# Softmax denominators summed on the Vector engine in a shared accumulator, with four ones-matmuls per query chunk

A Trainium2 kernel in raw Bass, reviewed for correctness before it was run.

## The reference

~~~python
import numpy as np
import jax
import jax.numpy as jnp
def _softmax(x, axis=-1):
    return jax.nn.softmax(x, axis=axis)
def _gelu(x):
    return jax.nn.gelu(x, approximate=True)
def _silu(x):
    return jax.nn.silu(x)
def _sigmoid(x):
    return jax.nn.sigmoid(x)
def _layernorm(x, axis=-1, eps=1e-05):
    m = jnp.mean(x, axis=axis, keepdims=True)
    v = jnp.var(x, axis=axis, keepdims=True)
    return (x - m) / jnp.sqrt(v + eps)
def _scatter_add(tgt, idx, src, axis=0):
    return tgt.at[idx].add(src)
def _segment_sum(src, seg, n):
    return jax.ops.segment_sum(src, seg, n)
kernel_name = 'mk_prb_d2_jaxref_r4_923ec0'
def setup_inputs(seed: int=0):
    np.random.seed(seed)
    _w = jnp.asarray
    def _L0_attn_setup():
        import jax, jax.numpy as jnp
        import numpy as np
        B, T, D, H = (2, 512, 512, 16)
        DH = D // H
        ROPE_BASE = 10000.0
        def _rope(x, cos, sin):
            x0 = x[..., 0::2]
            x1 = x[..., 1::2]
            r0 = cos * x0 - sin * x1
            r1 = sin * x0 + cos * x1
            return jnp.stack((r0, r1), axis=-1).reshape(x.shape)
        key = jax.random.key(seed)
        ks = jax.random.split(key, 5)
        s = D ** (-0.5)
        return {'X': jax.random.normal(ks[0], (B, T, D), dtype=jnp.float32), 'Wq': jax.random.normal(ks[1], (D, D), dtype=jnp.float32) * s, 'Wk': jax.random.normal(ks[2], (D, D), dtype=jnp.float32) * s, 'Wv': jax.random.normal(ks[3], (D, D), dtype=jnp.float32) * s, 'Wo': jax.random.normal(ks[4], (D, D), dtype=jnp.float32) * s}
    _L0_attn_in = _L0_attn_setup()
    def _L0_ffn_setup():
        import jax, jax.numpy as jnp
        import numpy as np
        DIM_IN = 512
        DIM_HIDDEN = 2048
        key = jax.random.key(seed)
        k_x, k_g, k_u, k_d = jax.random.split(key, 4)
        s_in = 1.0 / np.sqrt(DIM_IN)
        s_hid = 1.0 / np.sqrt(DIM_HIDDEN)
        x = jax.random.normal(k_x, (4, 512, DIM_IN), dtype=jnp.float32)
        w_gate = jax.random.uniform(k_g, (DIM_HIDDEN, DIM_IN), jnp.float32, -s_in, s_in)
        w_up = jax.random.uniform(k_u, (DIM_HIDDEN, DIM_IN), jnp.float32, -s_in, s_in)
        w_down = jax.random.uniform(k_d, (DIM_IN, DIM_HIDDEN), jnp.float32, -s_hid, s_hid)
        return {'x': x, 'w_gate': w_gate, 'w_up': w_up, 'w_down': w_down}
    _L0_ffn_in = _L0_ffn_setup()
    def _L1_attn_setup():
        import jax, jax.numpy as jnp
        import numpy as np
        D_MODEL = 512
        N_HEADS = 16
        HEAD_DIM = D_MODEL // N_HEADS
        BATCH = 2
        SEQ = 512
        def apply_rope(x):
            b, h, t, d = x.shape
            half = d // 2
            pos = jnp.arange(t, dtype=x.dtype)[:, None]
            inv_freq = 1.0 / 10000.0 ** (jnp.arange(half, dtype=x.dtype) / half)
            angles = pos * inv_freq[None, :]
            sin = jnp.sin(angles)[None, None]
            cos = jnp.cos(angles)[None, None]
            x1, x2 = (x[..., :half], x[..., half:])
            return jnp.concatenate([x1 * cos - x2 * sin, x1 * sin + x2 * cos], axis=-1)
        key = jax.random.key(seed)
        ks = jax.random.split(key, 5)
        scale = 1.0 / np.sqrt(D_MODEL)
        x = jax.random.normal(ks[0], (BATCH, SEQ, D_MODEL), dtype=jnp.float32)
        Wq = jax.random.normal(ks[1], (D_MODEL, D_MODEL), dtype=jnp.float32) * scale
        Wk = jax.random.normal(ks[2], (D_MODEL, D_MODEL), dtype=jnp.float32) * scale
        Wv = jax.random.normal(ks[3], (D_MODEL, D_MODEL), dtype=jnp.float32) * scale
        Wo = jax.random.normal(ks[4], (D_MODEL, D_MODEL), dtype=jnp.float32) * scale
        return {'x': x, 'Wq': Wq, 'Wk': Wk, 'Wv': Wv, 'Wo': Wo}
    _L1_attn_in = _L1_attn_setup()
    def _L1_ffn_setup():
        import jax, jax.numpy as jnp
        import numpy as np
        HIDDEN = 512
        INTER = 1408
        B, S = (2, 512)
        def _ternary(key, shape):
            return jax.random.randint(key, shape, -1, 2).astype(jnp.float32)
        key = jax.random.key(seed)
        ks = jax.random.split(key, 7)
        x = jax.random.normal(ks[0], (B, S, HIDDEN), dtype=jnp.float32)
        gate_w = _ternary(ks[1], (INTER, HIDDEN))
        up_w = _ternary(ks[2], (INTER, HIDDEN))
        down_w = _ternary(ks[3], (HIDDEN, INTER))
        gate_s = jax.random.uniform(ks[4], (INTER,), minval=0.01, maxval=0.1, dtype=jnp.float32)
        up_s = jax.random.uniform(ks[5], (INTER,), minval=0.01, maxval=0.1, dtype=jnp.float32)
        down_s = jax.random.uniform(ks[6], (HIDDEN,), minval=0.01, maxval=0.1, dtype=jnp.float32)
        return {'x': x, 'gate_w': gate_w, 'up_w': up_w, 'down_w': down_w, 'gate_s': gate_s, 'up_s': up_s, 'down_s': down_s}
    _L1_ffn_in = _L1_ffn_setup()
    _d = {'L0_attn_X': _L0_attn_in['X'], 'L0_attn_Wq': _L0_attn_in['Wq'], 'L0_attn_Wk': _L0_attn_in['Wk'], 'L0_attn_Wv': _L0_attn_in['Wv'], 'L0_attn_Wo': _L0_attn_in['Wo'], 'L0_ffn_w_gate': _L0_ffn_in['w_gate'], 'L0_ffn_w_up': _L0_ffn_in['w_up'], 'L0_ffn_w_down': _L0_ffn_in['w_down'], 'L1_attn_Wq': _L1_attn_in['Wq'], 'L1_attn_Wk': _L1_attn_in['Wk'], 'L1_attn_Wv': _L1_attn_in['Wv'], 'L1_attn_Wo': _L1_attn_in['Wo'], 'L1_ffn_gate_w': _L1_ffn_in['gate_w'], 'L1_ffn_up_w': _L1_ffn_in['up_w'], 'L1_ffn_down_w': _L1_ffn_in['down_w'], 'L1_ffn_gate_s': _L1_ffn_in['gate_s'], 'L1_ffn_up_s': _L1_ffn_in['up_s'], 'L1_ffn_down_s': _L1_ffn_in['down_s']}
    _x0 = _d['L0_attn_X']
    _d['L0_attn_X'] = jax.random.normal(jax.random.fold_in(jax.random.key(seed), 1), (2, 1024, 512), dtype=_x0.dtype)
    del _x0
    return _d
def reference(L0_attn_X, L0_attn_Wq, L0_attn_Wk, L0_attn_Wv, L0_attn_Wo, L0_ffn_w_gate, L0_ffn_w_up, L0_ffn_w_down, L1_attn_Wq, L1_attn_Wk, L1_attn_Wv, L1_attn_Wo, L1_ffn_gate_w, L1_ffn_up_w, L1_ffn_down_w, L1_ffn_gate_s, L1_ffn_up_s, L1_ffn_down_s):
    def _L0_attn_ref(X, Wq, Wk, Wv, Wo):
        import jax, jax.numpy as jnp
        import numpy as np
        B, T, D, H = (2, 512, 512, 16)
        DH = D // H
        ROPE_BASE = 10000.0
        def _rope(x, cos, sin):
            x0 = x[..., 0::2]
            x1 = x[..., 1::2]
            r0 = cos * x0 - sin * x1
            r1 = sin * x0 + cos * x1
            return jnp.stack((r0, r1), axis=-1).reshape(x.shape)
        b, t, d = X.shape
        Q = X @ Wq.T
        K = X @ Wk.T
        V = X @ Wv.T
        Qh = Q.reshape(b, t, H, DH).transpose(0, 2, 1, 3)
        Kh = K.reshape(b, t, H, DH).transpose(0, 2, 1, 3)
        Vh = V.reshape(b, t, H, DH).transpose(0, 2, 1, 3)
        theta = ROPE_BASE ** (-2.0 * jnp.arange(DH // 2, dtype=jnp.float32) / DH)
        angles = jnp.arange(t, dtype=jnp.float32)[:, None] * theta[None, :]
        cos = jnp.cos(angles).astype(X.dtype)
        sin = jnp.sin(angles).astype(X.dtype)
        Qr = _rope(Qh, cos, sin)
        Kr = _rope(Kh, cos, sin)
        scores = jnp.einsum('bhqd,bhkd->bhqk', Qr, Kr) * DH ** (-0.5)
        causal = jnp.triu(jnp.ones((t, t), dtype=bool), 1)
        scores = jnp.where(causal, jnp.finfo(scores.dtype).min, scores)
        pattern = jax.nn.softmax(scores, axis=-1)
        heads = jnp.einsum('bhqk,bhkd->bqhd', pattern, Vh).reshape(b, t, d)
        return heads @ Wo.T
    def _L0_ffn_ref(x, w_gate, w_up, w_down):
        import jax, jax.numpy as jnp
        import numpy as np
        DIM_IN = 512
        DIM_HIDDEN = 2048
        gate = jnp.einsum('bsd,hd->bsh', x, w_gate)
        up = jnp.einsum('bsd,hd->bsh', x, w_up)
        gated = jax.nn.silu(gate) * up
        return jnp.einsum('bsh,dh->bsd', gated, w_down)
    def _L1_attn_ref(x, Wq, Wk, Wv, Wo):
        import jax, jax.numpy as jnp
        import numpy as np
        D_MODEL = 512
        N_HEADS = 16
        HEAD_DIM = D_MODEL // N_HEADS
        BATCH = 2
        SEQ = 512
        def apply_rope(x):
            b, h, t, d = x.shape
            half = d // 2
            pos = jnp.arange(t, dtype=x.dtype)[:, None]
            inv_freq = 1.0 / 10000.0 ** (jnp.arange(half, dtype=x.dtype) / half)
            angles = pos * inv_freq[None, :]
            sin = jnp.sin(angles)[None, None]
            cos = jnp.cos(angles)[None, None]
            x1, x2 = (x[..., :half], x[..., half:])
            return jnp.concatenate([x1 * cos - x2 * sin, x1 * sin + x2 * cos], axis=-1)
        b, t, _ = x.shape
        def proj(W):
            y = jnp.einsum('btd,ed->bte', x, W)
            return y.reshape(b, t, N_HEADS, HEAD_DIM).transpose(0, 2, 1, 3)
        q = apply_rope(proj(Wq))
        k = apply_rope(proj(Wk))
        v = proj(Wv)
        scores = jnp.einsum('bhqd,bhkd->bhqk', q, k) / np.sqrt(HEAD_DIM)
        causal = jnp.tril(jnp.ones((t, t), dtype=bool))
        scores = jnp.where(causal[None, None], scores, -jnp.inf)
        attn = jax.nn.softmax(scores, axis=-1)
        out = jnp.einsum('bhqk,bhkd->bhqd', attn, v)
        out = out.transpose(0, 2, 1, 3).reshape(b, t, D_MODEL)
        return jnp.einsum('btd,ed->bte', out, Wo)
    def _L1_ffn_ref(x, gate_w, up_w, down_w, gate_s, up_s, down_s):
        import jax, jax.numpy as jnp
        import numpy as np
        HIDDEN = 512
        INTER = 1408
        B, S = (2, 512)
        def _ternary(key, shape):
            return jax.random.randint(key, shape, -1, 2).astype(jnp.float32)
        b, s, h = x.shape
        xf = x.reshape(b * s, h)
        g = jnp.einsum('th,ih->ti', xf, gate_w) * gate_s
        u = jnp.einsum('th,ih->ti', xf, up_w) * up_s
        hdn = jax.nn.silu(g) * u
        out = jnp.einsum('ti,hi->th', hdn, down_w) * down_s
        return out.reshape(b, s, -1)
    x = L0_attn_X
    xn = _layernorm(x, axis=-1)
    x = x + _L0_attn_ref(xn, L0_attn_Wq, L0_attn_Wk, L0_attn_Wv, L0_attn_Wo) + _L0_ffn_ref(xn, L0_ffn_w_gate, L0_ffn_w_up, L0_ffn_w_down)
    xn = _layernorm(x, axis=-1)
    x = x + _L1_attn_ref(xn, L1_attn_Wq, L1_attn_Wk, L1_attn_Wv, L1_attn_Wo) + _L1_ffn_ref(xn, L1_ffn_gate_w, L1_ffn_up_w, L1_ffn_down_w, L1_ffn_gate_s, L1_ffn_up_s, L1_ffn_down_s)
    return x
_drawn_inputs = setup_inputs
def setup_inputs(seed=0):
    import zlib
    import numpy as np
    out = dict(_drawn_inputs(seed))
    spreads = {}
    factors = {}
    for name, (base, spread) in spreads.items():
        noise = np.random.default_rng([zlib.crc32(name.encode()), seed]).standard_normal(out[name].shape)
        drawn = base * np.exp(spread * noise) if base else spread * noise
        out[name] = jnp.asarray(drawn.astype(out[name].dtype))
    for name, factor in factors.items():
        out[name] = (out[name] * factor).astype(out[name].dtype)
    return out
~~~

## The kernel before

This version passed the check below.

Parts that the change does not touch are left out, as marked.

~~~python
from contextlib import ExitStack
import concourse.bass as bass
from concourse import mybir
P = 128
B, T, D = 2, 1024, 512
H, DH = 16, 32
HG = P // DH
NG = H // HG
KC = D // P
RT = T // P
W = 512
NC = T // W
TPC = W // P
F0, F1 = 2048, 1408
CH = (F0 // P, F1 // P)
PAIRS = (2, 1)
EPS = 1e-5
SCALE = float(DH) ** -0.5
MASKED = -1e38
STACK = 3 * DH
SHIFT = STACK + 2
F32, F32R, BF16 = mybir.dt.float32, mybir.dt.float32r, mybir.dt.bfloat16
ALU = mybir.AluOpType
ACT = mybir.ActivationFunctionType
AX = mybir.AxisListType
NAT = [(qb, part, (min(qb + 1, TPC) if part == 0 else qb + 1 - TPC) * P)
       for qb in range(RT) for part in range(1 + (qb >= TPC))]
SETS = [(c, kb) for c in range(NC) for kb in range(TPC * (c + 1))]
GU_PARTS = 3
def mlp(layer, sizes):
    out, downs = [], []
    for j, nfc in enumerate(sizes):
        for blk in range(NC):
            for fc in range(nfc):
                last = blk == NC - 1 and fc == nfc - 1
                out += [[("part", "gate", j, blk, fc, k)] for k in range(GU_PARTS - 1)]
                out.append([("gate", j, blk, fc, nfc)] + [("w", "G")] * last)
                out, downs = out + downs, []
                out += [[("part", "up", j, blk, fc, k)] for k in range(GU_PARTS - 1)]
                out.append([("up", j, blk, fc, nfc), ("gated", j, blk, fc, nfc)] + [("w", "U")] * last)
            for i in range(TPC):
                downs.append([("down", j, blk, i, nfc), ("add_down", j, blk, i, nfc)])
            if blk == NC - 1:
                downs[-1].append(("w", "D"))
    return out + downs
def natural():
    return [[("nat", h, u)] for h in range(HG) for u in range(len(NAT))]
def diagonal(i):
    c, kb = SETS[i]
    return kb >= TPC * c
def weighted():
    st = [[[("st", 0, h) for h in two] for two in ((0, 1), (2, 3))]]
    st[0][1].append(("causal", 0))
    for i in range(1, len(SETS) + 1):
        scores = [("st", i, h) for h in range(HG)] if i < len(SETS) else []
        if i < len(SETS) and diagonal(i):
            scores.append(("causal", i))
        now = [scores[:2] + [("pv", i - 1)], scores[2:] + [("sums", i - 1)]]
        c, kb = SETS[i - 1]
        if kb == TPC * (c + 1) - 1:
            now[-1].append(("heads", c))
        st.append(now)
    return st
def projections():
    proj = [[("proj", t)] + [("rotate", t - 1)] * (t > 0) for t in range(2 * NC)]
    proj.append([("rotate", 2 * NC - 1)])
    proj[0].insert(0, ("v_slice", 1))
    return proj
def output(c):
    return [[("wo", c, i), ("add_wo", c, i)] for i in range(TPC)]
def norms(layer, tiles):
    out = []
    for k, rt in enumerate(tiles):
        now = [("xn", layer, rt)] if k == 0 else []
        now += [("xn", layer, tiles[k + 1])] if k + 1 < len(tiles) else []
        out.append(now + [("norm", rt)])
    return out
FILL = {"turn0": (8, 26, 8, 4), "turn1": (5, 14, 4, 4), "tail0": (10, 23, 8, 14), "tail1": (7, 30, 8, 10)}
ENDS = ("rrppsxpxpxxpwwwwD", "rprpsxpxpxxpwwwwD")
LATE = {"turn0": (1, 2, 9, 2, 0), "turn1": (3, 3, 6, 2, 0), "tail0": (2, 4, 5, 2, 0), "tail1": (0, 2, 6, 2, 0)}
SPLIT = {"turn0": 3, "turn1": 2, "tail0": 1, "tail1": 4}
SHARES = {"turn0": (2, 2), "turn1": (2,), "tail0": (2, 2), "tail1": (2, 2, 1)}
def turn(layer, tail):
    name = ("turn", "tail")[tail] + str(layer)
    pieces = mlp(layer, SHARES[name])
    a, b, c, d = FILL[name]
    e = len(pieces) - a - b - c - d
    take = iter(pieces)
    def some(k):
        return [next(take) for _ in range(k)]
    out = ([[("v_load", 1 - layer)]] if tail else []) + some(a)
    nat = merged(natural(), some(b))
    if layer == 0:
        nat.insert(20, [("w", "A")])
# ... lines 95 to 129 left out
def opening(layer):
    out = []
    if layer == 0:
        out = [("stats", 0, 0), ("v_weights", 0)] + [x for piece in norms(0, range(TPC)) for x in piece] + [("keep", 0)]
    proj = [("proj", t) for t in range(2 * NC)]
    values = [("values", rt) for rt in range(RT)]
    later = norms(layer, range(TPC, RT))
    out += [("stats", layer, 1)] + ([proj[0], values[0]], [values[0], proj[0]])[layer] + [values[1]] + later[0] + [values[2]] + later[1] + [values[3]]
    out += later[2] + later[3] + [("keep", 1)] * (layer == 0)
    out += [values[4], ("rotate", 0), proj[1], values[5], ("rotate", 1), proj[2], values[6], ("rotate", 2), proj[3], values[7],
            ("rotate", 3)]
    for k, x in enumerate(out):
        if x[0] == "values":
            out[k] = x + (max(0, sum(y[0] == "norm" and y[1] >= TPC for y in out[:k]) - max(0, x[1] + 1 - TPC)),)
    return out + [("v_slice", 0)]
ADDS = {
    "v_load": {"d_wv": 16},
    "v_weights": {"d_rope": 16, "v_wv": 1, "g_wv": 1},
    "stats": {"v_chain": 2 * TPC + 5, "v_var": 1, "a_std": 1},
    "keep": {"a_keep": 1},
    "x_next": {"d_x0": 16, "d_x1": 16},
    "xn": {"v_xn": 1},
    "norm": {"p_xt": 1, "a_xh": 1, "v_dfree": 1},
    "values": {"p_v": 1, "a_val": 1},
    "v_slice": {"d_v": 16},
    "proj": {"p_proj": 1, "v_cos": 1, "v_swap": 1, "g_sin": 1},
    "rotate": {"v_rope": 1, "a_rh": 1, "g_rl": 1},
    "nat": {"p_nat": 1, "v_max": 1},
    "shift": {"v_chain": 2, "v_m": 1, "p_shift": 1, "v_shift": 1, "d_shift": 32},
    "st": {"p_st": 1, "a_exp": 1},
    "causal": {"g_causal": 1},
    "pv": {},
    "sums": {"p_pv": 1},
    "heads": {"a_heads": 1},
    "recip": {"v_recip": 1},
    "scaled": {"v_heads": 1, "a_ah": 1, "g_al": 1},
    "wo": {"p_wo": 1},
    "add_wo": {"v_dfree": 1},
    "part": {},
    "gate": {"p_gate": 1, "a_tanh": 1},
    "up": {"p_up": 1},
    "gated": {"v_gate": 1, "v_h": 1, "a_hh": 1, "g_hl": 1},
    "down": {"p_down": 1},
    "add_down": {"v_dfree": 1},
    "w": {"a_hi": 1, "g_lo": 1},
    "store": {},
}
STACKS = 3 * 16
SLOTS = {"open0": "", "turn0": "A0 G1 U0 O1 D0 G1 U0 D1", "tail0": "A0 G1 U0 O1 D0 G1 U0 D1",
         "open1": "", "turn1": "O1 A0 G0 U1 D0", "tail1": "O1 A0 G1 U0 D1 G0 U1 D0 G1 U0 D1"}
SPLITS_OPEN = "ADGU"
SEMS = sorted({x for a in ADDS.values() for x in a} | {"raw0", "g_ds", "raw1", "d_x0", "d_x1", "d_out"} | {f"d_stack{h}" for h in range(HG)})
CREDIT = {s: 0 if s[0] == "d" or s[:3] == "raw" else 1 for s in SEMS}
CREDIT.update(v_dfree=2, g_hl=2, d_out=16)
class Count:
    def __init__(self):
        self.n = dict(CREDIT)
        self.n["a_hi"] += len(SPLITS_OPEN)
        self.n["g_lo"] += len(SPLITS_OPEN)
        self.n["raw0"] += 16
        self.loops = []
# ... lines 191 to 228 left out
REGIONS = []
for _l in (0, 1):
    REGIONS += [(f"open{_l}", opening(_l), 1), (f"turn{_l}", turn(_l, False), NG - 1), (f"tail{_l}", turn(_l, True), 1)]
LAYER = {region: int(region[-1]) for region, _, _ in REGIONS}
MLP_STEP = {"turn0": 2 * PAIRS[0], "turn1": 2 * PAIRS[1]}
# ... lines 234 to 258 left out
SIZES_OF = tuple(SHARES[f"turn{_l}"] * (NG - 1) + SHARES[f"tail{_l}"] for _l in (0, 1))
PLAN, SCALED = plan_loads()
def last_splits(region):
# ... lines 262 to 269 left out
    if i == 0:
        ways.append(list(SPLITS_OPEN))
    ways = ["".join(x[0] for x in w_) for w_ in ways]
    return {k: min(len(w_) - 1 - w_.rfind(k) if k in w_ else 0 for w_ in ways) for k in "AOGUD"}
PER_BATCH = total(REGIONS)
def two_layers(nc, x, wqk, wo, wv, wgate, wup, wdown, rope, scales, down_s, out):
    ctx = ExitStack()
    with ctx:
        def sb(name, shape, dt=F32):
            return ctx.enter_context(nc.sbuf_tensor(name, shape, dt))
        def bank(name):
            return ctx.enter_context(nc.psum_tensor(name, [P, W], F32))
        sem = {s: ctx.enter_context(nc.semaphore(s)) for s in SEMS}
        s_const = ctx.enter_context(nc.semaphore("s_const"))
        d_const = ctx.enter_context(nc.semaphore("d_const"))
        s_seen = ctx.enter_context(nc.semaphore("s_seen"))
        s_vconst = ctx.enter_context(nc.semaphore("s_vconst"))
        xres = sb("xres", [P, RT, D])
        xh, xl = sb("xh", [P, KC, T], F32R), sb("xl", [P, KC, T], F32R)
        val = sb("val", [P, RT, D])
        vh = sb("vh", [P, RT, P])
        raw = sb("raw", [P, 2, 2 * W])
        wqkh, wqkl = sb("wqkh", [P, 2, KC, P], F32R), sb("wqkl", [P, 2, KC, P], F32R)
        woh, wol = sb("woh", [P, D], F32R), sb("wol", [P, D], F32R)
        wgh, wgl = sb("wgh", [P, 2, KC, P], F32R), sb("wgl", [P, 2, KC, P], F32R)
        wuh, wul = sb("wuh", [P, 2, KC, P], F32R), sb("wul", [P, 2, KC, P], F32R)
        wdh, wdl = sb("wdh", [P, 2, D], F32R), sb("wdl", [P, 2, D], F32R)
        QS, KS = sb("QS", [P, HG, T], F32R), sb("KS", [P, HG, T], F32R)
        wvh = QS[:, 0:2, :].rearrange("p a (b n) -> p (a b) n", n=D)
        wvl = QS[:, 2:4, :].rearrange("p a (b n) -> p (a b) n", n=D)
        swapped = sb("swapped", [P, 2, W])
        trig = sb("trig", [P, 2, T])
        wv_raw = trig[:, :, :].rearrange("p a (b n) -> p (a b) n", n=D)
        pr = sb("pr", [P, 8, W])
        flat_h = [pr[:, 2 * NC * k:2 * NC * k + NC, :].rearrange("p c n -> p (c n)") for k in range(2)]
        flat_l = [pr[:, 2 * NC * k + NC:2 * NC * (k + 1), :].rearrange("p c n -> p (c n)") for k in range(2)]
        xn = sb("xn", [P, 2, D])
        heads, denom = sb("heads", [P, W]), sb("denom", [P, W])
        ah, al = sb("ah", [P, W], F32R), sb("al", [P, W], F32R)
        tt = sb("tt", [P, 2, W])
        hh, hl = sb("hh", [P, 2, W], F32R), sb("hl", [P, 2, W], F32R)
        ds = sb("ds", [P, D])
        ident = sb("ident", [P, P])
        mask = sb("mask", [P, W], BF16)
        ones = sb("ones", [P, DH])
        mp = sb("mp", [P, HG * RT, 2])
        mx = sb("mx", [P, HG * RT])
        mm = sb("mm", [P, P // (HG * RT), HG * RT])
        mt = sb("mt", [2 * HG * RT, P], F32R)
        stat6 = sb("stat6", [P, RT, 6])
        mv = sb("mv", [P, RT, 2])
        st = sb("st", [P, NC, 6, TPC])
        sc = sb("sc", [P, CH[1], 2])
        half_gs, both_s = sb("half_gs", [P, CH[1]]), sb("both_s", [P, CH[1]])
        S = [bank("S0"), bank("S1")]
        G, U = bank("G"), bank("U")
        Dk = [bank("D0"), bank("D1")]
        O, E = bank("O"), bank("E")
        NB = S + [O, E]
        SPLIT_TO = {"A": (wqkh, wqkl), "O": (woh, wol), "G": (wgh, wgl), "U": (wuh, wul), "D": (wdh, wdl)}
        SIZE = {"A": 2 * W, "O": W, "G": 2 * W, "U": 2 * W, "D": 2 * W}
        FREED_BY = {"A": "p_proj", "O": "p_wo", "G": "p_gate", "U": "p_up", "D": "p_down"}
        def flat(t):
            return t[:, :] if len(t.shape) == 2 else t[:, :, :].rearrange("p a b -> p (a b)") \
                if len(t.shape) == 3 else t[:, :, :, :].rearrange("p a b c -> p (a b c)")
        FIRST = {"A": raw[:, 0, :], "D": tt[:, :, :].rearrange("p a b -> p (a b)"),
                 "G": pr[:, 4:6, :].rearrange("p a b -> p (a b)"), "U": pr[:, 6:8, :].rearrange("p a b -> p (a b)")}
        d_first = {k: ctx.enter_context(nc.semaphore(f"d_first_{k}")) for k in SPLITS_OPEN[1:]}
        def load(sp, kind, at, dst, done):
# ... lines 339 to 344 left out
            sp.dma_start(dst, src).then_inc(sem[done] if done else d_first[kind], 16)
        def walk(eng, part):
            with eng.Fori(0, B) as b:
                n = Count()
                n.eng, n.b = eng, b
                n.loops.append((b, PER_BATCH))
                n.part = part
                for region, steps, times in REGIONS:
# ... lines 353 to 357 left out
                    if times == 1:
                        walk_steps(n, steps)
                        continue
                    start = dict(n.n)
                    with eng.Fori(0, times) as g:
                        per = total([(region, steps, 1)])
                        n.loops.append((g, per))
                        n.bases = {}
                        n.turns = n.turns_w = g
                        walk_steps(n, steps)
                        n.loops.pop()
                    for k in start:
                        n.n[k] = start[k] + times * (n.n[k] - start[k])
        def walk_steps(n, steps):
            for s in steps:
                if s[0] in n.part:
                    n.part[s[0]](n, *s[1:])
                n.did(s, n.region)
                if s[0] == "w":
                    n.w_ready[s[1]] = n.n["g_lo"]
        def chunk(n, j, fc):
            at = n.turns * (2 * PAIRS[1]) + (2 * j + fc)
            return bass.ds(at, 1)
        def proj_bank(n, t):
            return S[t % 2] if n.region[:4] == "open" else NB[t]
        block = ctx.enter_context(nc.Block())
        @block.sync
        def _(sp):
            for s in SEMS:
                if CREDIT[s]:
                    sp.sem_inc(sem[s], CREDIT[s])
            sp.dma_start(sc[:, :, :], scales).then_inc(d_const, 16)
            sp.dma_start(ds[:, :], down_s).then_inc(d_const, 16)
            def first_rows(c):
                sp.dma_start(val[:, c * TPC:(c + 1) * TPC, :], x[0, c * W:(c + 1) * W, :].rearrange("(t p) d -> p t d", p=P)) \
                    .then_inc(sem[f"d_x{c}"], 16)
            first_rows(0)
            load(sp, "A", 0, raw[:, 0, :], "raw0")
            sp.dma_start(wv_raw, wv[0].rearrange("p (c n) -> p c n", c=KC)).then_inc(sem["d_wv"], 16)
# ... lines 397 to 402 left out
            def v_load(n, layer):
                sp.wait_ge(sem["g_rl"], n("g_rl"))
                sp.dma_start(wv_raw, wv[layer].rearrange("p (c n) -> p c n", c=KC)).then_inc(sem["d_wv"], 16)
            def v_weights(n, layer):
                sp.wait_ge(sem["g_wv"], n("g_wv", 1))
                sp.dma_start(trig[:, :, :], rope[layer]).then_inc(sem["d_rope"], 16)
# ... lines 409 to 416 left out
            def v_slice(n, ahead):
                sp.wait_ge(sem["p_pv"], n("p_pv"))
                sp.wait_ge(sem["a_val"], n("a_val"))
                sp.dma_start(vh[:, :, :], val[:, :, bass.ds((n.turns + ahead) * P, P)]).then_inc(sem["d_v"], 16)
            def rotate(n, t):
                if t % NC < NC - 1:
                    return
# ... lines 424 to 428 left out
                for h in range(HG):
                    for r, src in enumerate(flats):
                        sp.dma_start((KS, QS)[qk][r * DH:(r + 1) * DH, h, :].bitcast(F32),
                                     src[qk][h * DH:(h + 1) * DH, :]).then_inc(sem[f"d_stack{h}"], 16)
            def shift(n):
                sp.wait_ge(sem["v_shift"], n("v_shift", 1))
                for k in range(2):
                    sp.dma_start(QS[STACK + k:STACK + k + 1, :, :].rearrange("o h (q n) -> o (h q) n", n=P).bitcast(F32),
                                 mt[k * HG * RT:(k + 1) * HG * RT, :].bitcast(F32)).then_inc(sem["d_shift"], 16)
            def w(n, kind):
                slot, nxt, at = PLAN[n.region][n.split]
# ... lines 440 to 452 left out
        def _(act):
            def stats(n, layer, c):
                act.wait_ge(sem["v_var"], n("v_var", 1))
                act.activation(st[:, c, 1, :], st[:, c, 0, :], ACT.Sqrt).then_inc(sem["a_std"], 1)
            def keep(n, c):
                act.wait_ge(sem[f"d_x{c}"], n(f"d_x{c}", 16))
                act.wait_ge(sem["d_out"], n("d_out"))
                act.copy(xres[:, c * TPC:(c + 1) * TPC, :], val[:, c * TPC:(c + 1) * TPC, :]) \
                    .then_inc(sem["a_keep"], 1)
            def norm(n, rt):
                act.wait_ge(sem["p_xt"], n("p_xt", 1))
                act.copy(xh[:, :, rt * P:(rt + 1) * P], Dk[n.dk()][:, :].rearrange("p (c n) -> p c n", c=KC)) \
                    .then_inc(sem["a_xh"], 1)
            def values(n, rt, behind):
                act.wait_ge(sem["p_v"], n("p_v", 1))
                if n.layer == 0 and rt % TPC == 0:
                    act.wait_ge(sem["a_keep"], n("a_keep"))
                act.copy(val[:, rt, :], (O, E)[rt % 2][:, :]).then_inc(sem["a_val"], 1)
            def other_bank(n, *_):
                n.dk()
            def rotate(n, t):
                act.wait_ge(sem["v_rope"], n("v_rope", 1))
                cols = slice((t % NC) * W, (t % NC + 1) * W)
                act.copy(flat_h[t // NC][:, cols].bitcast(F32R), flat_l[t // NC][:, cols]).then_inc(sem["a_rh"], 1)
            def st_(n, i, h):
                c, kb = SETS[i]
                skip = max(0, kb - TPC * c) * P
                act.wait_ge(sem["p_st"], n("p_st", 1))
                act.wait_ge(sem["p_pv"], n("p_pv"))
                act.activation(pr[:, (i * HG + h) % 8, skip:W], S[h % 2][:, skip:W], ACT.Exp, scale=SCALE) \
                    .then_inc(sem["a_exp"], 1)
            def heads_(n, c):
                act.wait_ge(sem["p_pv"], n("p_pv"))
                act.wait_ge(sem["g_al"], n("g_al"))
                act.copy(heads[:, :], O[:, :])
                act.copy(denom[:, :], E[:, :]).then_inc(sem["a_heads"], 1)
            def scaled(n, c):
                act.wait_ge(sem["v_heads"], n("v_heads", 1))
                act.wait_ge(sem["p_wo"], n("p_wo"))
                act.copy(ah[:, :], heads[:, :]).then_inc(sem["a_ah"], 1)
            def gate(n, j, blk, fc, nfc):
                act.wait_ge(sem["p_gate"], n("p_gate", 1))
                act.wait_ge(sem["g_hl"], n("g_hl", -1))
                par = (blk * nfc + fc) % 2
                act.activation(tt[:, par, :], G[:, :], ACT.Tanh,
                               scale=half_gs[:, chunk(n, j, fc)] if n.layer else 0.5).then_inc(sem["a_tanh"], 1)
            def gated(n, j, blk, fc, nfc):
                act.wait_ge(sem["v_h"], n("v_h", 1))
# ... lines 501 to 514 left out
            act.wait_ge(s_vconst, 2)
            walk(act, dict(stats=stats, keep=keep, norm=norm, values=values, rotate=rotate, st=st_, heads=heads_, gate=gate,
                           gated=gated, scaled=scaled, down=other_bank, wo=other_bank, w=w))
        @block.gpsimd
        def _(pool):
# ... lines 520 to 530 left out
            for i, kind in enumerate(SPLITS_OPEN):
                pool.wait_ge(sem["a_hi"], CREDIT["a_hi"] + i + 1)
                low(kind, FIRST[kind]).then_inc(sem["g_lo"], 1)
            def v_weights(n, layer):
                pool.wait_ge(sem["v_wv"], n("v_wv", 1))
                pool.tensor_tensor(wvl, wv_raw, wvh.bitcast(F32), ALU.subtract).then_inc(sem["g_wv"], 1)
            def w(n, kind):
                slot = PLAN[n.region][n.split][0]
                if SCALED[n.region, n.split]:
                    pool.wait_ge(sem[f"raw{slot}"], n(f"raw{slot}", 16))
                    for fc in range(2):
                        half = raw[:, slot, fc * D:(fc + 1) * D]
                        ins = pool.tensor_tensor(half, half, ds[:, :], ALU.mult)
                    ins.then_inc(sem["g_ds"], 1)
                pool.wait_ge(sem["a_hi"], n("a_hi", 1))
                low(kind, raw[:, slot, :]).then_inc(sem["g_lo"], 1)
            def gated(n, j, blk, fc, nfc):
                pool.wait_ge(sem["a_hh"], n("a_hh", 1))
                pool.tensor_tensor(hl[:, fc, :], tt[:, (blk * nfc + fc) % 2, :], hh[:, fc, :].bitcast(F32), ALU.subtract) \
                    .then_inc(sem["g_hl"], 1)
            def proj(n, t):
                pool.wait_ge(sem["v_swap"], n("v_swap", 1))
                sw = swapped[:, t % 2, :]
                pool.tensor_tensor(sw, sw, trig[:, 1, (t % NC) * W:(t % NC + 1) * W], ALU.mult).then_inc(sem["g_sin"], 1)
            def rotate(n, t):
                pool.wait_ge(sem["a_rh"], n("a_rh", 1))
                cols = slice((t % NC) * W, (t % NC + 1) * W)
                lo = flat_l[t // NC][:, cols]
                pool.tensor_tensor(lo.bitcast(F32R), lo, flat_h[t // NC][:, cols], ALU.subtract).then_inc(sem["g_rl"], 1)
            def scaled(n, c):
                pool.wait_ge(sem["a_ah"], n("a_ah", 1))
                pool.tensor_tensor(al[:, :], heads[:, :], ah[:, :].bitcast(F32), ALU.subtract).then_inc(sem["g_al"], 1)
            def causal(n, i):
                c, kb = SETS[i]
                skip = (kb - TPC * c) * P
                pool.wait_ge(sem["a_exp"], n("a_exp"))
                pool.sem_inc(s_seen, 1)
                blocks = pr[:, i * HG % 8:i * HG % 8 + HG, skip:skip + P]
                pool.affine_select(out=blocks, in_=blocks, pattern=[[0, HG], [1, P]], compare_op=ALU.is_ge, fill=0.0,
                                   base=0, channel_multiplier=-1).then_inc(sem["g_causal"], 1)
            walk(pool, dict(causal=causal, v_weights=v_weights, w=w, gated=gated, proj=proj, rotate=rotate, scaled=scaled))
        @block.vector
        def _(dve):
            dve.memset(ones[:, :], 1.0)
            dve.memset(mp[:, :, :], -3e38)
            dve.memset(mm[:, :, :], 0.0)
            dve.memset(KS[STACK:P, :, :].bitcast(F32), 1.0)
            dve.wait_ge(d_const, 32)
            dve.tensor_scalar(half_gs[:, :], sc[:, :, 0], 0.5, None, ALU.mult).then_inc(s_vconst, 1)
            dve.wait_ge(s_vconst, 1)
            dve.tensor_tensor(both_s[:, :], half_gs[:, :], sc[:, :, 1], ALU.mult).then_inc(s_vconst, 1)
            dve.wait_ge(s_vconst, 2)
            dve.wait_ge(s_const, 4)
            def linker(n):
                k = [0]
                def link(ins, ordered=True):
                    k[0] += 1
                    ins.then_inc(sem["v_chain"], 1)
                    if ordered:
                        dve.wait_ge(sem["v_chain"], n("v_chain", k[0]))
                return link
            def v_weights(n, layer):
                dve.wait_ge(sem["d_wv"], n("d_wv", 16))
                dve.wait_ge(sem["p_st"], n("p_st"))
                dve.tensor_copy(wvh, wv_raw).then_inc(sem["v_wv"], 1)
            def stats(n, layer, c):
                link = linker(n)
                if layer == 0:
# ... lines 599 to 606 left out
                for rt in tiles:
                    link(dve.bn_aggr(mv[:, rt, :], stat6[:, rt, :]), rt == tiles[-1])
                dve.tensor_scalar(t[:, 0, :], mv[:, tiles[0]:tiles[-1] + 1, 1], EPS, None, ALU.add).then_inc(sem["v_var"], 1)
                dve.wait_ge(sem["v_var"], n("v_var", 1))
                dve.wait_ge(sem["a_std"], n("a_std", 1))
# ... lines 612 to 615 left out
                link(dve.tensor_scalar(t[:, 5, :], t[:, 3, :], 2.0, None, ALU.mult))
            def xn_(n, layer, rt):
                dve.wait_ge(sem["p_xt"], n("p_xt", -1 if rt % TPC > 1 else 0))
                dve.tensor_scalar(xn[:, rt % 2, :], (xres if layer else val)[:, rt, :], mv[:, rt, 0:1],
                                  st[:, rt // TPC, 5, rt % TPC:rt % TPC + 1], ALU.subtract, ALU.mult).then_inc(sem["v_xn"], 1)
            def norm(n, rt):
                dve.wait_ge(sem["a_xh"], n("a_xh", 1))
                dve.tensor_tensor(xl[:, :, rt * P:(rt + 1) * P],
                                  Dk[n.dk()][:, :].rearrange("p (c n) -> p c n", c=KC),
                                  xh[:, :, rt * P:(rt + 1) * P].bitcast(F32), ALU.subtract) \
                    .then_inc(sem["v_dfree"], 1)
            def proj(n, t):
                cols = slice((t % NC) * W, (t % NC + 1) * W)
                if t == 0:
# ... lines 630 to 633 left out
                dve.tensor_tensor(flat_l[t // NC][:, cols], src[:, :], trig[:, 0, cols], ALU.mult).then_inc(sem["v_cos"], 1)
                dve.stream_shuffle(swapped[:, t % 2, :], src[:, :], [i ^ 1 for i in range(32)]).then_inc(sem["v_swap"], 1)
            def rotate(n, t):
                turned = flat_l[t // NC][:, (t % NC) * W:(t % NC + 1) * W]
                ahead = -1 if n.region[:4] == "turn" and t < 2 * NC - 1 else 0
                dve.wait_ge(sem["v_cos"], n("v_cos", ahead))
                dve.wait_ge(sem["g_sin"], n("g_sin", ahead))
                dve.tensor_tensor(turned, turned, swapped[:, t % 2, :], ALU.add).then_inc(sem["v_rope"], 1)
            def nat(n, h, u):
                qb, part, w_ = NAT[u]
                dve.wait_ge(sem["p_nat"], n("p_nat", 1))
                s, most = NB[(h * len(NAT) + u) % 4][:, 0:w_], mp[:, h * RT + qb, part:part + 1]
                if qb * P - part * W == w_ - P:
                    dve.sem_inc(s_seen, 1)
                    ins = dve.tensor_tensor_reduce(s, s, mask[:, W - w_:W], 1.0, -3e38, ALU.add, ALU.max, most)
                else:
                    ins = dve.tensor_reduce(most, s, AX.X, ALU.max)
                ins.then_inc(sem["v_max"], 1)
            def shift(n):
                link = linker(n)
                dve.wait_ge(sem["v_max"], n("v_max"))
                link(dve.tensor_reduce(mx[:, :], mp[:, :, :], AX.X, ALU.max))
                link(dve.tensor_scalar(mm[:, 0, :].bitcast(F32R), mx[:, :], -1.0, None, ALU.mult))
                dve.scalar_tensor_tensor(mm[:, 1, :], mx[:, :], -1.0, mm[:, 0, :], ALU.mult, ALU.subtract) \
                    .then_inc(sem["v_m"], 1)
                dve.wait_ge(sem["p_shift"], n("p_shift", 1))
                dve.tensor_copy(mt[:, :], E[0:2 * HG * RT, 0:P]).then_inc(sem["v_shift"], 1)
            def recip(n, c, k):
                dve.wait_ge(sem["a_heads"], n("a_heads"))
                half = slice(k * W // 2, (k + 1) * W // 2)
                dve.reciprocal(denom[:, half], denom[:, half]).then_inc(sem["v_recip"], 1)
            def scaled(n, c):
                dve.wait_ge(sem["v_recip"], n("v_recip"))
                dve.tensor_tensor(heads[:, :], heads[:, :], denom[:, :], ALU.mult).then_inc(sem["v_heads"], 1)
            def add(n, done, rt):
                dve.wait_ge(sem[done], n(done))
                dve.wait_ge(sem["v_dfree"], n("v_dfree"))
                d = Dk[n.dk()]
                dve.tensor_tensor(xres[:, rt, :], d[:, :], xres[:, rt, :], ALU.add).then_inc(sem["v_dfree"], 1)
            def add_wo(n, c, i):
                add(n, "p_wo", c * TPC + i)
            def add_down(n, j, blk, i, nfc):
                add(n, "p_down", blk * TPC + i)
            def gated(n, j, blk, fc, nfc):
                t = tt[:, (blk * nfc + fc) % 2, :]
                dve.wait_ge(sem["a_tanh"], n("a_tanh"))
                dve.scalar_tensor_tensor(t, t, 1.0, G[:, :], ALU.add, ALU.mult).then_inc(sem["v_gate"], 1)
                dve.wait_ge(sem["v_gate"], n("v_gate", 1))
                dve.wait_ge(sem["p_up"], n("p_up"))
                dve.scalar_tensor_tensor(t, t, both_s[:, chunk(n, j, fc)] if n.layer else 0.5, U[:, :],
                                         ALU.mult, ALU.mult).then_inc(sem["v_h"], 1)
            walk(dve, dict(v_weights=v_weights, stats=stats, xn=xn_, norm=norm, proj=proj, rotate=rotate, nat=nat, shift=shift,
                           recip=recip, scaled=scaled, add_wo=add_wo, add_down=add_down, gated=gated))
        @block.tensor
        def _(pe):
            pe.wait_ge(s_const, 4)
            pe.wait_ge(s_vconst, 2)
            def three(dst, terms, k=0, parts=1):
                seq = [m for (ah_, al_), (bh, bl) in terms for m in ((ah_, bh), (ah_, bl), (al_, bh))]
                size = len(seq) // parts
                for i in range(k * size, (k + 1) * size):
                    a, b_ = seq[i]
                    ins = pe.matmul(dst, a, b_, start=i == 0, stop=i == len(seq) - 1)
                return ins
            def norm(n, rt):
                pe.wait_ge(sem["v_xn"], n("v_xn", -1 if rt % TPC < TPC - 1 else 0))
                pe.wait_ge(sem["v_dfree"], n("v_dfree", -1))
                d = Dk[n.dk()]
                for c in range(KC):
                    ins = pe.transpose(d[:, c * P:(c + 1) * P], xn[:, rt % 2, c * P:(c + 1) * P], ident[:, :])
                ins.then_inc(sem["p_xt"], 1)
            def values(n, rt, behind):
                if rt == 0:
# ... lines 707 to 713 left out
                three((O, E)[rt % 2][:, :], [((xh[:, c, rows], xl[:, c, rows]), (wvh[:, c, :], wvl[:, c, :]))
                                             for c in range(KC)]).then_inc(sem["p_v"], 1)
            def proj(n, t):
                if t == 0:
                    pe.wait_ge(sem["g_lo"], n.ready("A"))
                if n.region[:4] == "open":
                    pe.wait_ge(sem["v_dfree"], n("v_dfree"))
                if t < 2:
                    pe.wait_ge(sem["a_exp"], n("a_exp"))
                else:
                    if n.region[:4] == "open":
# ... lines 725 to 729 left out
                three(proj_bank(n, t)[:, :], [((wqkh[:, qk, c, :], wqkl[:, qk, c, :]), (xh[:, c, cols], xl[:, c, cols]))
                                       for c in range(KC)]).then_inc(sem["p_proj"], 1)
            def nat(n, h, u):
                if u == 0:
                    pe.wait_ge(sem[f"d_stack{h}"], n(f"d_stack{h}"))
# ... lines 735 to 740 left out
                k0 = part * W
                s = NB[(h * len(NAT) + u) % 4]
                wide = max(w_, 2 * P)
                pe.matmul(s[:, 0:wide], QS[0:STACK, h, qb * P:(qb + 1) * P], KS[0:STACK, h, k0:k0 + wide],
                          start=True, stop=True).then_inc(sem["p_nat"], 1)
            def shift(n):
                pe.wait_ge(sem["v_m"], n("v_m", 1))
                pe.transpose(E[:, 0:P], mm[:, :, :].rearrange("p a b -> p (a b)"), ident[:, :]) \
                    .then_inc(sem["p_shift"], 1)
            def st_(n, i, h):
                c, kb = SETS[i]
                if i == 0 and h == 0:
                    pe.wait_ge(sem["d_shift"], n("d_shift"))
                skip = max(0, kb - TPC * c) * P
                first = min(skip, W - 2 * P)
                if i or h >= 2:
                    pe.wait_ge(sem["a_exp"], n("a_exp", -1))
                pe.matmul(S[h % 2][:, first:W], KS[0:SHIFT, h, kb * P:(kb + 1) * P],
                          QS[0:SHIFT, h, c * W + first:(c + 1) * W], start=True, stop=True).then_inc(sem["p_st"], 1)
            def pv(n, i):
                c, kb = SETS[i]
                skip = max(0, kb - TPC * c) * P
                if i == 0:
                    pe.wait_ge(sem["d_v"], n("d_v"))
                if kb == 0:
                    pe.wait_ge(sem["a_heads"], n("a_heads"))
                if diagonal(i):
                    pe.wait_ge(sem["g_causal"], n("g_causal"))
                else:
                    pe.wait_ge(sem["a_exp"], n("a_exp", -2))
                for h in range(HG):
                    pe.matmul(O[h * DH:(h + 1) * DH, skip:W], vh[:, kb, h * DH:(h + 1) * DH],
                              pr[:, (i * HG + h) % 8, skip:W], start=kb == 0, stop=kb == TPC * (c + 1) - 1)
            def sums(n, i):
                c, kb = SETS[i]
                skip = max(0, kb - TPC * c) * P
                for h in range(HG):
                    ins = pe.matmul(E[h * DH:(h + 1) * DH, skip:W], ones[:, :], pr[:, (i * HG + h) % 8, skip:W],
                                    start=kb == 0, stop=kb == TPC * (c + 1) - 1)
                ins.then_inc(sem["p_pv"], 1)
            def wo_(n, c, i):
                if c == 0 and i == 0:
                    pe.wait_ge(sem["g_lo"], n.ready("O"))
                if i == 0:
                    pe.wait_ge(sem["g_al"], n("g_al"))
                pe.wait_ge(sem["v_dfree"], n("v_dfree", -1))
                rows = slice(i * P, (i + 1) * P)
                three(Dk[n.dk()][:, :], [((ah[:, rows], al[:, rows]), (woh[:, :], wol[:, :]))]) \
                    .then_inc(sem["p_wo"], 1)
            def gate_up(n, kind, j, blk, fc, k):
                wh, wl, dst, w_kind, free = {"gate": (wgh, wgl, G, "G", "v_gate"), "up": (wuh, wul, U, "U", "v_h")}[kind]
                if k == 0 and blk == 0 and fc == 0:
                    pe.wait_ge(sem["g_lo"], n.ready(w_kind))
                if k == 0:
                    pe.wait_ge(sem[free], n(free))
# ... lines 796 to 817 left out
def kernel(**inputs):
# ... lines 819 to 849 left out
    args = [nc.dram_tensor(k, v.shape, mybir.dt.from_np(v.dtype), kind="ExternalInput").ap()
            for k, v in arrays.items()]
    args.append(nc.dram_tensor("out_dram", (B, T, D), F32, kind="ExternalOutput").ap())
# ... lines 853 to 855 left out
~~~

## The change

The softmax row sums used to cost a ones-matmul per head for every key block. The change keeps a running elementwise sum of the exponentials in `acc` on the Vector engine, so TensorE needs only four ones-matmuls per query chunk. The first key block of chunk 0 is exponentiated straight into `acc`, and chunk 1 begins with a copy. `acc` takes the space of `swapped` and `xn`, which are idle during that phase, and the new semaphores `v_acc` and `p_sums` order its users.

~~~diff
--- before.py
+++ after.py
@@ -54,12 +54,14 @@
     for i in range(1, len(SETS) + 1):
         scores = [("st", i, h) for h in range(HG)] if i < len(SETS) else []
         if i < len(SETS) and diagonal(i):
             scores.append(("causal", i))
-        now = [scores[:2] + [("pv", i - 1)], scores[2:] + [("sums", i - 1)]]
+        now = [scores[:2] + [("pv", i - 1)], scores[2:]]
+        if i > 1:
+            now[0].append(("acc", i - 1))
         c, kb = SETS[i - 1]
         if kb == TPC * (c + 1) - 1:
-            now[-1].append(("heads", c))
+            now[-1] += [("sums", c), ("heads", c)]
         st.append(now)
     return st
 def projections():
     proj = [[("proj", t)] + [("rotate", t - 1)] * (t > 0) for t in range(2 * NC)]
@@ -157,10 +159,11 @@
     "nat": {"p_nat": 1, "v_max": 1},
     "shift": {"v_chain": 2, "v_m": 1, "p_shift": 1, "v_shift": 1, "d_shift": 32},
     "st": {"p_st": 1, "a_exp": 1},
     "causal": {"g_causal": 1},
-    "pv": {},
-    "sums": {"p_pv": 1},
+    "pv": {"p_pv": 1},
+    "acc": {"v_acc": 1},
+    "sums": {"p_sums": 1},
     "heads": {"a_heads": 1},
     "recip": {"v_recip": 1},
     "scaled": {"v_heads": 1, "a_ah": 1, "g_al": 1},
     "wo": {"p_wo": 1},
@@ -296,15 +299,15 @@
         wdh, wdl = sb("wdh", [P, 2, D], F32R), sb("wdl", [P, 2, D], F32R)
         QS, KS = sb("QS", [P, HG, T], F32R), sb("KS", [P, HG, T], F32R)
         wvh = QS[:, 0:2, :].rearrange("p a (b n) -> p (a b) n", n=D)
         wvl = QS[:, 2:4, :].rearrange("p a (b n) -> p (a b) n", n=D)
-        swapped = sb("swapped", [P, 2, W])
+        acc = sb("acc", [P, HG, W])
+        swapped, xn = acc[:, 0:2, :], acc[:, 2:4, :]
         trig = sb("trig", [P, 2, T])
         wv_raw = trig[:, :, :].rearrange("p a (b n) -> p (a b) n", n=D)
         pr = sb("pr", [P, 8, W])
         flat_h = [pr[:, 2 * NC * k:2 * NC * k + NC, :].rearrange("p c n -> p (c n)") for k in range(2)]
         flat_l = [pr[:, 2 * NC * k + NC:2 * NC * (k + 1), :].rearrange("p c n -> p (c n)") for k in range(2)]
-        xn = sb("xn", [P, 2, D])
         heads, denom = sb("heads", [P, W]), sb("denom", [P, W])
         ah, al = sb("ah", [P, W], F32R), sb("al", [P, W], F32R)
         tt = sb("tt", [P, 2, W])
         hh, hl = sb("hh", [P, 2, W], F32R), sb("hl", [P, 2, W], F32R)
@@ -377,8 +380,10 @@
                     n.w_ready[s[1]] = n.n["g_lo"]
         def chunk(n, j, fc):
             at = n.turns * (2 * PAIRS[1]) + (2 * j + fc)
             return bass.ds(at, 1)
+        def weights(i):
+            return pr[:, i * HG % 8:i * HG % 8 + HG, :] if i else acc
         def proj_bank(n, t):
             return S[t % 2] if n.region[:4] == "open" else NB[t]
         block = ctx.enter_context(nc.Block())
         @block.sync
@@ -477,13 +482,18 @@
             def st_(n, i, h):
                 c, kb = SETS[i]
                 skip = max(0, kb - TPC * c) * P
                 act.wait_ge(sem["p_st"], n("p_st", 1))
-                act.wait_ge(sem["p_pv"], n("p_pv"))
-                act.activation(pr[:, (i * HG + h) % 8, skip:W], S[h % 2][:, skip:W], ACT.Exp, scale=SCALE) \
+                later = -1 if h >= 2 else 0
+                act.wait_ge(sem["p_pv"], n("p_pv", later if i else 0))
+                if i:
+                    act.wait_ge(sem["v_acc"], n("v_acc", later if i > 1 else 0))
+                else:
+                    act.wait_ge(sem["p_sums"], n("p_sums"))
+                act.activation(weights(i)[:, h, skip:W], S[h % 2][:, skip:W], ACT.Exp, scale=SCALE) \
                     .then_inc(sem["a_exp"], 1)
             def heads_(n, c):
-                act.wait_ge(sem["p_pv"], n("p_pv"))
+                act.wait_ge(sem["p_sums"], n("p_sums"))
                 act.wait_ge(sem["g_al"], n("g_al"))
                 act.copy(heads[:, :], O[:, :])
                 act.copy(denom[:, :], E[:, :]).then_inc(sem["a_heads"], 1)
             def scaled(n, c):
@@ -564,9 +574,9 @@
                 c, kb = SETS[i]
                 skip = (kb - TPC * c) * P
                 pool.wait_ge(sem["a_exp"], n("a_exp"))
                 pool.sem_inc(s_seen, 1)
-                blocks = pr[:, i * HG % 8:i * HG % 8 + HG, skip:skip + P]
+                blocks = weights(i)[:, :, skip:skip + P]
                 pool.affine_select(out=blocks, in_=blocks, pattern=[[0, HG], [1, P]], compare_op=ALU.is_ge, fill=0.0,
                                    base=0, channel_multiplier=-1).then_inc(sem["g_causal"], 1)
             walk(pool, dict(causal=causal, v_weights=v_weights, w=w, gated=gated, proj=proj, rotate=rotate, scaled=scaled))
         @block.vector
@@ -657,8 +667,24 @@
                 dve.scalar_tensor_tensor(mm[:, 1, :], mx[:, :], -1.0, mm[:, 0, :], ALU.mult, ALU.subtract) \
                     .then_inc(sem["v_m"], 1)
                 dve.wait_ge(sem["p_shift"], n("p_shift", 1))
                 dve.tensor_copy(mt[:, :], E[0:2 * HG * RT, 0:P]).then_inc(sem["v_shift"], 1)
+            def accumulate(n, i):
+                c, kb = SETS[i]
+                skip = max(0, kb - TPC * c) * P
+                if diagonal(i):
+                    dve.wait_ge(sem["g_causal"], n("g_causal"))
+                dve.wait_ge(sem["a_exp"], n("a_exp", -2 if i < len(SETS) - 1 else 0))
+                if i == 1:
+                    dve.wait_ge(sem["p_pv"], n("p_pv", -1))
+                total_, now = acc[:, :, skip:W], weights(i)[:, :, skip:W]
+                if kb:
+                    dve.wait_ge(sem["v_acc"], n("v_acc"))
+                    ins = dve.tensor_tensor(total_, total_, now, ALU.add)
+                else:
+                    dve.wait_ge(sem["p_sums"], n("p_sums"))
+                    ins = dve.tensor_copy(total_, now)
+                ins.then_inc(sem["v_acc"], 1)
             def recip(n, c, k):
                 dve.wait_ge(sem["a_heads"], n("a_heads"))
                 half = slice(k * W // 2, (k + 1) * W // 2)
                 dve.reciprocal(denom[:, half], denom[:, half]).then_inc(sem["v_recip"], 1)
@@ -681,9 +707,9 @@
                 dve.wait_ge(sem["v_gate"], n("v_gate", 1))
                 dve.wait_ge(sem["p_up"], n("p_up"))
                 dve.scalar_tensor_tensor(t, t, both_s[:, chunk(n, j, fc)] if n.layer else 0.5, U[:, :],
                                          ALU.mult, ALU.mult).then_inc(sem["v_h"], 1)
-            walk(dve, dict(v_weights=v_weights, stats=stats, xn=xn_, norm=norm, proj=proj, rotate=rotate, nat=nat, shift=shift,
+            walk(dve, dict(acc=accumulate, v_weights=v_weights, stats=stats, xn=xn_, norm=norm, proj=proj, rotate=rotate, nat=nat, shift=shift,
                            recip=recip, scaled=scaled, add_wo=add_wo, add_down=add_down, gated=gated))
         @block.tensor
         def _(pe):
             pe.wait_ge(s_const, 4)
@@ -768,17 +794,16 @@
                     pe.wait_ge(sem["g_causal"], n("g_causal"))
                 else:
                     pe.wait_ge(sem["a_exp"], n("a_exp", -2))
                 for h in range(HG):
-                    pe.matmul(O[h * DH:(h + 1) * DH, skip:W], vh[:, kb, h * DH:(h + 1) * DH],
-                              pr[:, (i * HG + h) % 8, skip:W], start=kb == 0, stop=kb == TPC * (c + 1) - 1)
-            def sums(n, i):
-                c, kb = SETS[i]
-                skip = max(0, kb - TPC * c) * P
+                    ins = pe.matmul(O[h * DH:(h + 1) * DH, skip:W], vh[:, kb, h * DH:(h + 1) * DH],
+                                    weights(i)[:, h, skip:W], start=kb == 0, stop=kb == TPC * (c + 1) - 1)
+                ins.then_inc(sem["p_pv"], 1)
+            def sums(n, c):
+                pe.wait_ge(sem["v_acc"], n("v_acc"))
                 for h in range(HG):
-                    ins = pe.matmul(E[h * DH:(h + 1) * DH, skip:W], ones[:, :], pr[:, (i * HG + h) % 8, skip:W],
-                                    start=kb == 0, stop=kb == TPC * (c + 1) - 1)
-                ins.then_inc(sem["p_pv"], 1)
+                    ins = pe.matmul(E[h * DH:(h + 1) * DH, :], ones[:, :], acc[:, h, :], start=True, stop=True)
+                ins.then_inc(sem["p_sums"], 1)
             def wo_(n, c, i):
                 if c == 0 and i == 0:
                     pe.wait_ge(sem["g_lo"], n.ready("O"))
                 if i == 0:
~~~

## The check

The check is the build for the chip, then a run in the instruction-level simulator with its race detector on. The run must end, and the outputs must be finite and agree with the reference within bounds. The ways it can end:

A. it passes
B. a data race: two accesses to the same memory (SBUF, PSUM or DRAM) that nothing orders, a PSUM bank conflict among them
C. a semaphore race: a wait that different increments can meet, or an increment or clear that is not ordered with a wait and can change what the wait sees
D. deadlock or hang: instructions wait on each other for ever, whether the build finds the cycle, the simulator stops, or the run times out
E. NaN or inf turns up in an output or on the way
F. wrong values: finite, but they differ from the reference by more than the check allows
G. a read of memory that was never written or still holds another tile's data, or an access out of bounds
H. the build refuses the kernel: no space, an operand or instruction that the hardware rules do not allow, or a check of the builder such as low-precision accumulation
I. the chip stops the program with an error

## The review, before the run

**Step order.** There are 12 sets: 0–3 for chunk 0 and 4–11 for chunk 1. Piece `st[i][0]` holds `st(i,0)`, `st(i,1)`, `pv(i-1)`, `acc(i-1)`. Piece `st[i][1]` holds `st(i,2)`, `st(i,3)`, then `causal(i)` where diagonal. `sums(0)` and `heads(0)` end `st[4][1]`; `sums(1)` and `heads(1)` end `st[12][1]`. Each turn gives 12 `p_pv`, 11 `v_acc` and 2 `p_sums`, matching the new `ADDS`.

**`pr` reuse.** Set i overwrites the half used by set i-2.
- At `st(i,0..1)`, `n("p_pv")` and `n("v_acc")` end with `pv(i-2)` and `acc(i-2)`.
- At h >= 2, `pv(i-1)` and `acc(i-1)` are already counted, and `later = -1` removes exactly those.
- At i = 1, no acc has been counted this turn, so `later if i > 1 else 0` is right. At i = 2, h >= 2, -1 removes `acc(1)` and leaves the previous turn's `acc(11)`.

**`acc` within a turn.**
- ACT writes set 0 after `p_sums`. Pool masks it after `a_exp`, and `pv(0)` reads it after `g_causal`.
- `acc(1)` overwrites it. It waits for `n("p_pv", -1)`; `pv(0)` and `pv(1)` are counted, so this means `pv(0)` is done. `g_causal` covers both masks.
- Later adds wait for `n("v_acc")`, which settles the same-engine read after write.
- `sums(0)` waits through `acc(3)`. `acc(4)` waits for `p_sums` before its copy. `sums(1)` waits through `acc(11)`.
- `acc(i)` waits for `a_exp` minus the two exponentials of set i+1, or minus none for i = 11. Both counts are exact.

**`acc` against `swapped` and `xn`.** This place deserves the least trust, because the tail's schedule is not shown.
- The next turn's `stream_shuffle` into `swapped` follows `recip`, which waits for `a_heads`, itself behind `p_sums`. It also consumes a projection that TensorE issues after `sums(1)`.
- ACT's next `st(0)` follows its own waits for `v_rope` and `p_xt`. These cover the DVE, Pool and TensorE uses of the aliases.
- Layer 1's first norms must sit in `tail0`, since `opening(1)` omits them. They need the last block-0 `add_down`. In the 64 MLP pieces those are 51–54. `FILL["tail0"]` puts them in the closing group or at the very end of the attention fill, so `xn` should be written after `sums(1)`. The visible numbers support this but do not fully prove it.

**PSUM.** `sums` writes all four quadrants and 512 columns of E with `start=True`, so `heads` reads nothing stale. For E and O, `pv(0)` and `pv(4)` wait for `a_heads`, before `sums` follows on the same engine. `heads` waits for `p_sums`, which follows the last `pv` in TensorE order, so O is complete too. The shift's use of E is closed through `v_shift`, the DMA and `d_shift`.

**Other waits on `p_pv`.** `v_slice` guards `vh`, read only by `pv`; the increment is on the last of its four matmuls.

**Deadlock.** Every new wait names an earlier step or an earlier engine of the same step. All engines walk one list, so no cycle appears. The new semaphores enter `SEMS` and receive their credit of 1 from `sp` before the constants are loaded.

**Shapes and space.** `acc` takes 8 KiB per partition, equal to the two buffers removed. W equals D, so `xn` fits. Integer indexing of an access pattern is already used on `wvh`. The semaphore total is about 67. DVE waits on more loop-dependent counts, so register use is a small unknown.

**Uninitialised reads and numerics.** Set 0 fills all 512 columns and `acc(4)` copies all 512. Later adds use only the written `skip:W`. Masked entries are zeroed before either reader. The sum stays in fp32, so only summation order changes.

Chances: A 86%, B 6%, C 1%, D 2%, E 0.5%, F 1.5%, G 0.5%, H 2%, I 0.5%.
Forecast: A.

## The result

The version passed the check. It also gave the right result on a Trainium2 chip.

## Which parts matter

Each of these was run through the same check:

- the change without its part at lines 481 to 485 (from `act.wait_ge(sem["p_pv"], n("p_pv"))`) of the kernel before: failed with a data race ("RaceCondition: Single-core race (core 0) / WRITE(pr) without proper synchronization with prior op READ(pr) which is DVE instruction #170, but this WRITE is only synchronized with DVE instructions through #169. / Prior Instruction I-8131 : DVE TensorTensor wait:S[v_acc]>=R[DVE_tmp_8128] out=[dt.float32@acc_set+128:[[2048, 128], [512, 4], [1, 384]]] in=[dt.float32@acc_set+128:[[2048, 128], [512, 4], [1, 384]], dt.float32@pr_set+2176:[[4096, 128], [512, 4], [1, 384]]] op=AluOpType.add  update:S[v_acc]++1")
- the change without its part at lines 685 to 780 (from `walk(dve, dict(v_weights=v_weights, stats=stats, xn=xn_, norm=norm, pr`) of the kernel before: deadlocked ("DeadlockException: Deadlock detected! / simulate(): machine quiescent with 8 timeline(s) still parked — deadlock: /   core 0 I-14791: parked on DeviceAcquire { device: Engine { engine: PE, component: WAIT_STAGE }, role: OTHER, parts: DeviceParts { mask: 65535, mode: 0 } }")

## Why

**The two halves of `pr`.** From set 1 on, set i writes `i * HG % 8` onwards, so from set 3 on sets i and i-2 share a half (set 0 now goes to `acc`). Before the change TensorE was the last to read a set there, after Pool's in-place mask where there is one. Now DVE reads it too, in `accumulate`, so ACT must wait for two readers.

- For heads 0 and 1, `n("p_pv")` and `n("v_acc")` end with `pv(i-2)` and `acc(i-2)`, because `pv(i-1)` and `acc(i-1)` come later in the same piece.
- For heads 2 and 3 both are already counted, and `later = -1 if h >= 2 else 0` takes one off each.

The run without lines 481 to 485 bears on this. It raced on a WRITE to `pr` against a DVE TensorTensor that had read `pr_set+2176` over 384 columns. That is the upper half with a skip of 128, which fits `acc(1)` and `acc(9)` and no other set. The write was ordered only through the DVE instruction before that read. The `p_pv` wait does not order ACT after that DVE read, so `act.wait_ge(sem["v_acc"], ...)` has to. The left-out part also held the destination `weights(i)` and the `p_sums` wait of `heads_`, so this run does not judge those alone.

**The counts.** The run without lines 685 to 780 dropped `acc=accumulate` from the DVE walk, and the new `pv` and `sums` with their increments, while `ADDS` still counted them. Counted on the printed code for a first turn:

- In code order `pv(0)` on TensorE comes first, and should raise `p_pv`; here it does not.
- ACT then reaches set 2, head 0, whose `n("p_pv")` includes `pv(0)`, and stops.
- TensorE goes on at most to `st(2, 2)`, which needs the exponential of set 2, head 0, and stops as well; where the MLP pieces lie in between is not printed.

The tool reported a deadlock with a PE instruction parked. It does not name the first unmet wait; that comes from the count. In the full change each of the three semaphores has one increment for each counted step.

**`acc` within a turn (no separate run).**

- `acc(1)` adds in place over set 0, which `pv(0)` reads as weights. `dve.wait_ge(sem["p_pv"], n("p_pv", -1))` means `pv(0)` is done, since `pv(1)` is already counted. The waits on `a_exp` and `g_causal` in the same step imply this too: they cover set 1's exponentials for heads 2 and 3, whose scores TensorE issues after `pv(0)`. So this wait states the order directly, and no run shows that it is needed.
- `acc(4)` is a copy over chunk 0's totals. Its `p_sums` wait orders it after `sums(0)`.
- ACT's set 0 of the next turn waits on `p_sums`, thus on `sums(1)`, which waited for every `v_acc`. This also orders set 1 after the earlier turn's `acc(11)`, so the zero chosen for `v_acc` at i = 1 is not the only thing that protects it.
- `dve.wait_ge(sem["v_acc"], n("v_acc"))` orders each add after the previous one on the same engine.

**PSUM.** Each ones-matmul in `sums` has `start=True` and writes its own 32 partitions of E. As the Trainium skill's PSUM page describes, a first matmul clears the status bits only in the quadrants it writes, so the four heads do not disturb one another. `heads_` waits for `p_sums`, which follows the last `pv` in TensorE order and so covers O too.

**Numbers.** All additions are fp32, and every reader of a diagonal set waits for `g_causal`. Only the summation order changes.

**Not settled.** `swapped` and `xn` now share bytes with `acc`. The pass with the race detector found no conflict, but part of the schedule that separates them is left out, and no run isolates it. The printed results give no error margins and no times.

## On a chip

This version gave the right result on a Trainium2 chip, so correctness there rests on a run. The simulator pass alone would have left open real engine timing; for back-to-back adds into `acc`, the Trainium skill's VectorE page reports stale same-engine reads when no semaphore stands between, and the code has the `v_acc` wait there. How many chip runs were made, and how fast they were, is not shown.

## The review in hindsight

The forecast was right. The deciding step was counting `later = -1` against the order of `pv` and `acc` within each piece, which showed that both readers of a `pr` half are waited for; the run without that part raced on `pr` against a DVE read.

There is one real flaw, in the place the review trusted least. It says that the last block-0 downs of `tail0` "are 51–54" of the 64 pieces. Counting `mlp(0, (2, 2))` as printed gives 12 pieces for the first block, 16 for each of the next two, then three gate pieces: 47. The four downs are therefore pieces 48 to 51. The slip places the last `add_down` three pieces too late, which favours the conclusion that `xn` is written after `sums(1)`. Most of the use of `FILL` is left out, so the corrected count neither proves nor refutes that conclusion; the review did mark it as unproved.

The deadlock paragraph is sound but brief. It could have said that a counted step whose handler is missing from a walk stops any engine that waits for its increment.

## What to carry to other kernels

When a buffer gains a reader on another engine, check that the next writer is ordered after that reader as well, by a wait on its semaphore or on something that follows it: the old reader's semaphore need not cover it, as the run that lost the `v_acc` wait showed. Where steps lie at different points of one shared list, work out each -1 or 0 offset separately for the uses before and after the counted step. When counts come from a table, check that every entry has a registered handler that really increments; the run that kept the table but lost the handler and the increments deadlocked.
